# A change to a kernel

A Trainium2 kernel in Tile. Each change is traced through the code before it is run; then its result is given, and at the end why.

## The inputs

From the reference program:

~~~python
kernel_name = 'mk_pixart_resid_d1_seqx_r4_b2ca75'
~~~

The reference program's inputs, by name, type and shape:

~~~text
x: float32 [2, 1024, 256]
cond_1024: float32 [2, 256]
ctx_1024: float32 [2, 77, 256]
L0_xcond_attn1_wq: float32 [256, 1024]
L0_xcond_attn1_wk: float32 [256, 1024]
L0_xcond_attn1_wv: float32 [256, 1024]
L0_xcond_attn1_wo: float32 [1024, 256]
L0_xcond_attn1_bo: float32 [256]
L0_xcond_attn2_wq: float32 [256, 1024]
L0_xcond_attn2_wk: float32 [256, 1024]
L0_xcond_attn2_wv: float32 [256, 1024]
L0_xcond_attn2_wo: float32 [1024, 256]
L0_xcond_attn2_bo: float32 [256]
L0_xcond_ff_w1: float32 [256, 2048]
L0_xcond_ff_b1: float32 [2048]
L0_xcond_ff_w2: float32 [1024, 256]
L0_xcond_ff_b2: float32 [256]
L0_xcond_norm1_w: float32 [256, 512]
L0_xcond_norm1_b: float32 [512]
L0_xcond_norm2_w: float32 [256, 512]
L0_xcond_norm2_b: float32 [512]
L0_xcond_norm3_w: float32 [256, 512]
L0_xcond_norm3_b: float32 [512]
L0_ffn_w1: float32 [1024, 256]
L0_ffn_b1: float32 [1024]
L0_ffn_w2: float32 [256, 1024]
L0_ffn_b2: float32 [256]
~~~

## The kernel

This version passes the check below. Parts that the changes do not touch are left out, as marked.

~~~python
from contextlib import ExitStack
import concourse.bass as bass
import concourse.tile as tile
from concourse import mybir
from concourse.masks import make_identity
from concourse._compat import with_exitstack
FP = mybir.dt.float32
BF = mybir.dt.bfloat16
AF = mybir.ActivationFunctionType
ALU = mybir.AluOpType
AX = mybir.AxisListType
ET = mybir.EngineType
P = 128
B, S, D = 2, 1024, 256
CTX = 77
H, DH = 16, 64
NP = H // 2
INNER = H * DH
DFF = 4 * D
F = 1024
NT = B * S // P
TB = S // P
DC = D // P
EPS = 1e-5
QSCALE = 1.0 / DH ** 0.5
MAGIC = 12582912.0
@with_exitstack
def block_kernel(ctx: ExitStack, tc: tile.TileContext, a: dict, out: bass.AP):
    nc = tc.nc
    PSUM = bass.MemoryType.PSUM
    def g(name):
        return a["L0_" + name]
    ps2 = ctx.enter_context(tc.tile_pool(name="ps2", bufs=2, space=PSUM))
    small_banks = ExitStack()
    def small_pools():
        nonlocal small_banks
        small_banks = ctx.enter_context(ExitStack())
        return [
            small_banks.enter_context(tc.tile_pool(name=n, bufs=2, space=PSUM))
            for n in ("pst", "psa")
        ]
    pst, psa = small_pools()
    def two_banks(name):
        return ps2.tile([P, 1024], FP, tag="s", name=name)
    def bank_t(shape=(P, 512), dt=FP, name="t"):
        return pst.tile(list(shape), dt, tag="t", name=name)
# ... lines 47 to 137 stand in the diff
    def stats(src, blocks):
        n = len(blocks)
        st = small.tile([P, n, 6], FP, tag="st", name="st")
        mv = small.tile([P, n, 2], FP, tag="mv", name="mv")
        rstd = small.tile([P, n], FP, tag="rstd", name="rstd")
        for i, t in enumerate(blocks):
            nc.vector.bn_stats(st[:, i, :], src[:, t, :])
            nc.vector.bn_aggr(mv[:, i, :], st[:, i, :])
        nc.vector.tensor_scalar_add(rstd, mv[:, :, 1], EPS)
        rsqrt(rstd, rstd)
        return mv, rstd
    def normed(dst, src, mv, rstd, i):
        nc.vector.tensor_scalar(
            dst, src, mv[:, i, 0:1], rstd[:, i : i + 1], ALU.subtract, ALU.mult
        )
    def adaln(n, b, xnpool):
        blocks = list(range(b * TB, (b + 1) * TB))
        mv, rstd = stats(r_sb, blocks)
        hT = hpool.tile([P, DC, S], FP, tag="hT", name=f"h{n}T_{b}")
        for half in range(2):
            xn = xnpool.tile([P, 4, D], FP, tag="xn", name=f"xn_{n}_{b}_{half}")
            for i in range(4):
                k = 4 * half + i
                normed(xn[:, i, :], r_sb[:, blocks[k], :], mv, rstd, k)
            for c in range(DC):
                pt = bank_t(name="pt_ln")
                for i in range(4):
                    nc.tensor.transpose(
                        pt[:, i * P : (i + 1) * P], xn[:, i, c * P : (c + 1) * P], ident
                    )
                nc.scalar.activation(
                    hT[:, c, half * 512 : (half + 1) * 512],
                    pt,
                    AF.Identity,
                    bias=scsh[:, n, 1, c, b : b + 1],
                    scale=scsh[:, n, 0, c, b : b + 1],
                )
        return hT
# ... lines 176 to 213 stand in the diff
                )
            o = held[at][:, half * 512 : (half + 1) * 512]
            if which == "q":
                nc.scalar.mul(o, pp, QSCALE)
            else:
                nc.scalar.copy(o, pp)
        def values(b, grp, t):
            if t == 0:
                vs[b, grp] = p2.tile([P, TB, 2 * P], FP, tag="v", name="v")
            pp = piece_bank("pv1")
            for i in range(2):
                for c in range(DC):
# ... lines 226 to 232 stand in the diff
            nc.scalar.copy(
                vs[b, grp][:, t : t + 2, :], pp.rearrange("p (t d) -> p t d", d=256)
            )
        def back_to_tokens(b, grp, t):
            aT = aTs[b, grp]
            po = piece_bank("po")
            for i in range(2):
                for pp in range(2):
# ... lines 241 to 247 stand in the diff
            rv = r_sb[:, b * TB + t : b * TB + t + 2, :]
            nc.vector.tensor_tensor(rv, po.rearrange("p (t d) -> p t d", d=D), rv, ALU.add)
        def place(u):
            return u // (2 * NP), u // 2 % NP, u % 2
        def scores(u, kb):
            b, pair, qh = place(u)
            sc = two_banks("sc")
            for j in range(2):
                rows = slice(j * DH, (j + 1) * DH)
                nc.tensor.matmul(
                    sc[:, j * 512 : (j + 1) * 512],
                    lhsT=kTs[b, pair][rows, kb * P : (kb + 1) * P],
                    rhs=qTs[b, pair][rows, qh * 512 : (qh + 1) * 512],
                    start=True,
                    stop=True,
                )
            sT[u, kb] = p3.tile([P, 1024], FP, tag="sT", name="sT")
            return sc
        def running_max(u, kb, sc):
            if kb == 1:
                maccs[u] = p2.tile([P, 1024], FP, tag="macc", name="macc")
            if kb:
                old = sT[u, 0] if kb == 1 else maccs[u]
                nc.vector.tensor_tensor(maccs[u], old, sc, ALU.max)
        def max_transposed(u):
            mt = two_banks("mt")
            for i in range(8):
                at = slice(i * P, (i + 1) * P)
                nc.tensor.transpose(mt[:, at], maccs[u][:, at], ident)
            mcols[u] = small.tile([P, 8], FP, tag="mcol", name="mcol")
            nc.vector.tensor_reduce(
                mcols[u], mt.rearrange("q (n k) -> q n k", k=P), AX.X, ALU.max
            )
            del maccs[u]
        def max_everywhere(u):
            mbs[u] = psx.tile([P, 1024], FP, tag="mb", name="mb")
            for i in range(8):
                nc.tensor.transpose(
                    mbs[u][:, i * P : (i + 1) * P],
                    mcols[u][:, i : i + 1].to_broadcast([P, P]),
                    ident,
                )
        def shifted(u, kb):
            nc.vector.tensor_tensor(sT[u, kb], sT[u, kb], mbs[u], ALU.subtract)
# ... lines 292 to 297 stand in the diff
                old = sT[u, 0] if kb == 1 else paccs[u]
                nc.gpsimd.tensor_tensor(paccs[u], old, t, ALU.add)
        def times_v(u, kb):
            b, pair, qh = place(u)
            if kb == 0:
                pavs[u] = psx.tile([P, 512], FP, tag="av", name="pav")
            for j in range(2):
                at = pair % 2 * P + j * DH
                nc.tensor.matmul(
                    pavs[u][j * DH : (j + 1) * DH, :],
                    lhsT=vs[b, pair // 2][:, kb, at : at + DH],
                    rhs=sT[u, kb][:, j * 512 : (j + 1) * 512],
                    start=(kb == 0),
                    stop=(kb == TB - 1),
                )
            del sT[u, kb]
        def home(u):
            b, pair, qh = place(u)
            return aTs[b, pair // 2][:, pair % 2, qh * 512 : (qh + 1) * 512]
        def evacuated(u):
            b, pair, qh = place(u)
# ... lines 319 to 355 stand in the diff
                nc.scalar.copy(sT[v, kb], sc)
            v = slot // SLOTS - 1 if q else slot // SLOTS - 2
            old = [(v, 2 * ((q - 1) % SLOTS) + i) for i in range(2)] if 0 <= v < NU else []
            for at in old:
                shifted(*at)
                exponential(*at)
            for v, kb, sc in new:
                running_max(v, kb, sc)
# ... lines 364 to 384 stand in the diff
    wq2 = load_in("xcond_attn2_wq")
    wo2 = load_out("xcond_attn2_wo")
    ffw1 = []
    for c in range(DC):
        t = wring2.tile([P, 2 * DFF], FP, tag="w", name=f"ffw1_{c}")
        nc.sync.dma_start(out=t, in_=g("xcond_ff_w1")[c * P : (c + 1) * P, :])
        ffw1.append(t)
    ffw2 = wring2.tile([P, DFF // P, D], FP, tag="w", name="ffw2")
    nc.sync.dma_start(out=ffw2, in_=g("xcond_ff_w2").rearrange("(c p) n -> p c n", p=P))
    w1raw = wring.tile([P, F // P, D], FP, tag="w", name="w1raw")
    nc.sync.dma_start(out=w1raw, in_=g("ffn_w1").rearrange("(c p) d -> p c d", p=P))
    w2raw = wring.tile([P, DC, F], FP, tag="w", name="w2raw")
    nc.sync.dma_start(out=w2raw, in_=g("ffn_w2").rearrange("(c p) f -> p c f", p=P))
    h2T = []
    with tc.tile_pool(name="cross1", bufs=1) as c1, tc.tile_pool(name="cross2", bufs=2) as c2:
        cT = c1.tile([P, DC, B, CTX], FP, name="cT")
        for b in range(B):
            pt = bank_t(name="pt_c")
            for c in range(DC):
                nc.tensor.transpose(
                    pt[:, c * P : c * P + CTX], ctx_sb[:, b, c * P : (c + 1) * P], ident[:CTX, :CTX]
                )
            nc.vector.tensor_copy(
                cT[:, :, b, :], pt[:, : DC * P].rearrange("p (c k) -> p c k", k=P)[:, :, :CTX]
            )
        k2T = c1.tile([P, NP, B, CTX], FP, name="k2T")
        for pair in range(NP):
            pp = bank_a("pk2")
            for c in range(DC):
                nc.tensor.matmul(
                    pp[:, : B * CTX],
                    lhsT=wk2[:, c, pair * P : (pair + 1) * P],
                    rhs=cT[:, c, :, :].rearrange("p b k -> p (b k)"),
                    start=(c == 0),
                    stop=(c == DC - 1),
                )
            nc.vector.tensor_copy(
                k2T[:, pair, :, :].rearrange("p b k -> p (b k)"), pp[:, : B * CTX]
            )
        v2 = c1.tile([CTX, B, INNER], FP, name="v2")
        for b in range(B):
            for half in range(2):
                pp = bank_a("pv2")
                for c in range(DC):
                    nc.tensor.matmul(
                        pp[:CTX, :],
                        lhsT=cT[:, c, b, :],
                        rhs=wv2[:, c, half * 512 : (half + 1) * 512],
                        start=(c == 0),
                        stop=(c == DC - 1),
                    )
                nc.vector.tensor_copy(v2[:, b, half * 512 : (half + 1) * 512], pp[:CTX, :])
        for b in range(B):
            h2T.append(adaln(1, b, xnpool))
            add_row(r_sb, b, bo2)
        def cross_softmax(q2T, b, j, q0):
            rows = slice(j * DH, (j + 1) * DH)
            sc = two_banks("sc2")
            for pair in range(NP):
                nc.tensor.matmul(
                    sc[:, pair * P : pair * P + CTX],
                    lhsT=q2T[rows, pair, q0 : q0 + P],
                    rhs=k2T[rows, pair, b, :],
                    start=True,
                    stop=True,
                )
            sv = sc.rearrange("p (h k) -> p h k", k=P)[:, :, :CTX]
            m = small.tile([P, NP], FP, tag="m8", name="m8", bufs=3)
            nc.vector.tensor_reduce(m, sv, AX.X, ALU.max)
            pr = c2.tile([P, NP, CTX], FP, tag="pr2", name="pr2", bufs=3)
            nc.vector.tensor_tensor(
                pr, sv, m.unsqueeze(2).to_broadcast([P, NP, CTX]), ALU.subtract
            )
            nc.scalar.activation(pr, pr, AF.Exp)
            tot = small.tile([P, NP], FP, tag="t8", name="t8", bufs=3)
            nc.vector.tensor_reduce(tot, pr, AX.X, ALU.add)
            nc.vector.reciprocal(tot, tot)
            nc.gpsimd.tensor_tensor(
                pr, pr, tot.unsqueeze(2).to_broadcast([P, NP, CTX]), ALU.mult
            )
            return pr
        def cross_transposed(pr, pT, col):
            for half in range(2):
                pt = bank_t(name="pt_p2")
                for i in range(4):
                    nc.tensor.transpose(
                        pt[:CTX, i * P : (i + 1) * P], pr[:, 4 * half + i, :], ident
                    )
                nc.scalar.copy(
                    pT[:, 4 * half : 4 * half + 4, col : col + P],
                    pt[:CTX, :].rearrange("p (k q) -> p k q", q=P),
                )
        def cross_out(b, qh, pTs, aT):
            for pair in range(NP):
                pav = bank_a("pav2")
                for j in range(2):
                    at = pair * P + j * DH
                    nc.tensor.matmul(
                        pav[j * DH : (j + 1) * DH, :],
                        lhsT=v2[:, b, at : at + DH],
                        rhs=pTs[j][:, pair, :],
# ... lines 486 to 488 left out
                nc.vector.tensor_copy(aT[:, pair, :], pav)
            for t in range(0, 4, 2):
                po = bank_a("po2")
                for i in range(2):
                    for pair in range(NP):
                        nc.tensor.matmul(
                            po[:, i * D : (i + 1) * D],
                            lhsT=aT[:, pair, (t + i) * P : (t + i + 1) * P],
                            rhs=wo2[:, pair, :],
                            start=(pair == 0),
                            stop=(pair == NP - 1),
                        )
                at = b * TB + qh * 4 + t
                rv = r_sb[:, at : at + 2, :]
                nc.vector.tensor_tensor(
                    rv, po.rearrange("p (t d) -> p t d", d=D), rv, ALU.add
                )
        late = []
        for b in range(B):
            for qh in range(2):
                q2T = c1.tile([P, NP, 512], FP, tag="q2T", name="q2T")
                for pair in range(NP):
                    pp = bank_a("pq2")
                    for c in range(DC):
                        nc.tensor.matmul(
                            pp,
                            lhsT=wq2[:, c, pair * P : (pair + 1) * P],
                            rhs=h2T[b][:, c, qh * 512 : (qh + 1) * 512],
                            start=(c == 0),
                            stop=(c == DC - 1),
                        )
                    if pair % 2:
                        nc.scalar.mul(q2T[:, pair, :], pp, QSCALE)
                    else:
                        nc.vector.tensor_scalar_mul(q2T[:, pair, :], pp, QSCALE)
                aT = c1.tile([P, NP, 512], FP, tag="aT2", name="aT2")
                pTs = [
                    c2.tile([CTX, NP, 512], FP, tag="pT2", name=f"pT2_{j}") for j in range(2)
                ]
                for qb in range(4):
                    for j in range(2):
# ... lines 530 to 534 left out
                        late.append(step)
                        if len(late) > 2:
                            late.pop(0)()
# ... lines 538 to 540 left out
    for b in range(B):
        h3T.append(adaln(2, b, xnpool))
        add_row(r_sb, b, ffb2)
    w1T = fpool.tile([P, DC, F], BF, name="w1T")
    w2T = fpool.tile([P, F // P, D], BF, name="w2T")
    with tc.tile_pool(name="glu", bufs=2) as gp:
        def ternary(raw, name):
            flat = raw.rearrange("p c n -> p (c n)")
            part = small.tile([P, 1], FP, tag="wpart", name="wpart")
            nc.vector.tensor_reduce(part, flat, AX.X, ALU.add, apply_absolute_value=True)
            pm = bank_a("pm")
            nc.tensor.matmul(pm[:, 0:1], lhsT=ones, rhs=part, start=True, stop=True)
            sw = fpool.tile([P, 1], FP, name="sw_" + name)
            nc.vector.tensor_scalar(sw, pm[:, 0:1], 1.0 / (F * D), 1e-5, ALU.mult, ALU.max)
            inv = small.tile([P, 1], FP, tag="winv", name="winv")
            nc.vector.reciprocal(inv, sw)
            nc.vector.tensor_scalar(flat, flat, inv, 1.0, ALU.mult, ALU.min)
            nc.vector.tensor_scalar(flat, flat, -1.0, MAGIC, ALU.max, ALU.add)
            wq = gp.tile([P, F * D // P], BF, tag="wq", name="wq_" + name)
            nc.vector.tensor_scalar(wq, flat, MAGIC, None, ALU.subtract)
            return wq, sw
        wq, sw1 = ternary(w1raw, "w1")
        for c in range(DC):
            pt = bank_t((P, F // P, P), BF, "pt_w1")
            for f in range(F // P):
                at = f * D + c * P
                nc.tensor.transpose(pt[:, f, :], wq[:, at : at + P], ident_bf)
            nc.vector.tensor_copy(w1T[:, c, :], pt.rearrange("p f q -> p (f q)"))
        wq, sw2 = ternary(w2raw, "w2")
        for half in range(2):
            pt = bank_t((P, 4, D), BF, "pt_w2")
            for i in range(4):
                for c in range(DC):
                    at = c * F + (4 * half + i) * P
                    nc.tensor.transpose(pt[:, i, c * P : (c + 1) * P], wq[:, at : at + P], ident_bf)
            nc.vector.tensor_copy(w2T[:, 4 * half : 4 * half + 4, :], pt)
        def glu_out(t0, gT):
            for t in range(0, 4, 2):
                po = bank_a("po3")
                for i in range(2):
                    for f in range(DFF // P):
                        nc.tensor.matmul(
                            po[:, i * D : (i + 1) * D],
# ... lines 584 to 588 left out
                rv = r_sb[:, t0 + t : t0 + t + 2, :]
                xw = gp.tile([P, 2, D], FP, tag="xw", name="xw")
                nc.sync.dma_start(out=xw, in_=xv[:, t0 + t : t0 + t + 2, :])
                nc.vector.tensor_tensor(
                    rv, po.rearrange("p (t d) -> p t d", d=D), rv, ALU.add
                )
                nc.gpsimd.tensor_tensor(rv, xw, rv, ALU.add)
        last = None
        for b in range(B):
            for half in range(2):
                gT = gp.tile([P, DFF // P, 512], FP, tag="gT", name="gT")
                for f in range(DFF // P):
                    pu = two_banks("pu")
                    for k in range(2):
                        for c in range(DC):
                            at = k * DFF + f * P
                            nc.tensor.matmul(
                                pu[:, k * 512 : (k + 1) * 512],
                                lhsT=ffw1[c][:, at : at + P],
                                rhs=h3T[b][:, c, half * 512 : (half + 1) * 512],
                                start=(c == 0),
                                stop=(c == DC - 1),
                            )
                    ge = gp.tile([P, 512], FP, tag="ge", name="ge", bufs=3)
                    nc.scalar.activation(
                        ge, pu[:, 512:], AF.Gelu, bias=vecT[:, 20 + f : 21 + f]
                    )
                    nc.vector.scalar_tensor_tensor(
                        gT[:, f, :], pu[:, :512], vecT[:, 12 + f : 13 + f], ge, ALU.add, ALU.mult
# ... lines 618 to 620 left out
                last = (b * TB + half * 4, gT)
        glu_out(*last)
    mid_stack.close()
    x_sb = r_sb
    with tc.tile_pool(name="q1", bufs=1) as q1, tc.tile_pool(name="q2", bufs=2) as q2:
        def scales(ssq, am, width, sw, name):
            rms = q1.tile([P, NT], FP, name="rms_" + name)
            qs = q1.tile([P, NT], FP, name="qs_" + name)
            inv = q1.tile([P, NT], FP, name="inv_" + name)
            nc.vector.tensor_scalar(rms, ssq, 1.0 / width, EPS, ALU.mult, ALU.add)
            rsqrt(rms, rms)
            nc.vector.tensor_tensor(am, am, rms, ALU.mult)
            nc.vector.tensor_scalar_max(am, am, 1e-5)
            nc.vector.reciprocal(qs, am)
            nc.vector.tensor_scalar_mul(qs, qs, 127.0)
            nc.vector.tensor_scalar(inv, am, 1.0 / 127.0, sw, ALU.mult, ALU.mult)
            return rms, qs, inv
        def quantised_T(src, n, t, rms, qs):
            tmp = q2.tile([P, n * P], FP, tag=f"tmp{n}", name="tmp")
            nc.vector.tensor_scalar(
                tmp, src, rms[:, t : t + 1], qs[:, t : t + 1], ALU.mult, ALU.mult
# ... lines 642 to 644 left out
            nc.vector.tensor_scalar(
                qi.rearrange("p n q -> p (n q)"), tmp, MAGIC, MAGIC, ALU.add, ALU.subtract
            )
            pt = bank_t((P, n, P), BF, "pt_q")
            for i in range(n):
                nc.tensor.transpose(pt[:, i, :], qi[:, i, :], ident_bf)
            qT = q2.tile([P, n, P], BF, tag=f"qT{n}", name="qT")
            nc.scalar.copy(qT, pt)
            return qT
        ssq1 = q1.tile([P, NT], FP, name="ssq1")
        am1 = q1.tile([P, NT], FP, name="am1")
        ssq2 = q1.tile([P, NT], FP, name="ssq2")
        am2 = q1.tile([P, NT], FP, name="am2")
        hg = q1.tile([P, NT, F], FP, name="hg")
        def measure(src, width, ssq, am, t):
            sq = q1.tile([P, F], BF, tag="sq", name="sq")
            nc.scalar.activation(sq[:, :width], src, AF.Square, accum_out=ssq[:, t : t + 1])
            nc.vector.tensor_reduce(
                am[:, t : t + 1], src, AX.X, ALU.max, apply_absolute_value=True
            )
        z = q1.tile([P, NT, D], FP, name="z")
        mv, rstd = stats(x_sb, list(range(NT)))
        for t in range(NT):
            normed(z[:, t, :], x_sb[:, t, :], mv, rstd, t)
            measure(z[:, t, :], D, ssq1, am1, t)
        for b in range(B):
            add_row(x_sb, b, qb2)
        rms, qs, inv = scales(ssq1, am1, D, sw1, "1")
        nextT = quantised_T(z[:, 0, :], DC, 0, rms, qs)
        for t in range(NT):
            zT = nextT
            if t + 1 < NT:
                nextT = quantised_T(z[:, t + 1, :], DC, t + 1, rms, qs)
            pu = two_banks("pu1")
            for half in range(2):
                for c in range(DC):
                    nc.tensor.matmul(
                        pu[:, half * 512 : (half + 1) * 512],
                        lhsT=zT[:, c, :],
                        rhs=w1T[:, c, half * 512 : (half + 1) * 512],
                        start=(c == 0),
                        stop=(c == DC - 1),
                    )
            hv = hg[:, t, :]
            nc.vector.scalar_tensor_tensor(
                hv, pu, inv[:, t : t + 1], qb1, ALU.mult, ALU.add
            )
            nc.scalar.activation(hv, hv, AF.Gelu)
            measure(hv, F, ssq2, am2, t)
        rms, qs, inv = scales(ssq2, am2, F, sw2, "2")
        ov = out.rearrange("b (t p) d -> p (b t) d", p=P)
        nextT = quantised_T(hg[:, 0, :], F // P, 0, rms, qs)
        for t in range(NT):
            hqT = nextT
            if t + 1 < NT:
                nextT = quantised_T(hg[:, t + 1, :], F // P, t + 1, rms, qs)
            po = bank_a("po4")
            for f in range(F // P):
                nc.tensor.matmul(
                    po[:, :D],
# ... lines 705 to 707 left out
                    stop=(f == F // P - 1),
                )
            nc.vector.scalar_tensor_tensor(
                x_sb[:, t, :], po[:, :D], inv[:, t : t + 1], x_sb[:, t, :], ALU.mult, ALU.add
# ... lines 712 to 718 left out
_INS = (["x", "cond_1024", "ctx_1024"] + ["L0_xcond_" + n for n in _X]
        + ["L0_ffn_w1", "L0_ffn_b1", "L0_ffn_w2", "L0_ffn_b2"])
def kernel(**inputs):
# ... lines 722 to 734 left out
    o = nc.dram_tensor("out_0_dram", (B, S, D), FP, kind="ExternalOutput").ap()
# ... lines 736 to 739 left out
~~~

## The check

Each version is built for the chip and then run in the instruction-level simulator with its race detector on. The run must end, and the outputs must be finite and agree with the reference within bounds. A version can fail by a data race, a semaphore race, a deadlock, NaN or inf, wrong values, a read of memory that it has not written, or a refusal by the build. The simulator fills memory that was never written with NaN and refuses most reads of bytes that still belong to an earlier tile. Tile gives a tile its slot at its first write; tiles of one tag take their slots in the order in which the code first writes them, while other ready work may be reordered; a deadlock over slots is found when the kernel is built.

## Change 1, to the kernel above

~~~diff
--- before.py
+++ after.py
@@ -47,91 +47,22 @@
     def bank_a(name="acc"):
         return psa.tile([P, 512], FP, tag="a", name=name)
     const = ctx.enter_context(tc.tile_pool(name="const", bufs=1))
-    wring = ctx.enter_context(tc.tile_pool(name="wring", bufs=4))
     small = ctx.enter_context(tc.tile_pool(name="small", bufs=2))
     hpool = ctx.enter_context(tc.tile_pool(name="hT", bufs=2))
     r_sb = const.tile([P, NT, D], FP, name="r_sb")
     xv = a["x"].rearrange("b (t p) d -> p (b t) d", p=P)
-    x_stack = ExitStack()
-    xpool = x_stack.enter_context(tc.tile_pool(name="x0", bufs=1))
-    xnpool = x_stack.enter_context(tc.tile_pool(name="xn0", bufs=2))
-    x_in = xpool.tile([P, NT, D], FP, name="x_in")
-    for i in range(0, NT, 4):
-        nc.sync.dma_start(out=x_in[:, i : i + 4, :], in_=xv[:, i : i + 4, :])
-    NV = 32
-    start_stack = ExitStack()
     ident = const.tile([P, P], FP, name="ident")
     make_identity(nc, ident)
     ident_bf = const.tile([P, P], BF, name="ident_bf")
-    nc.vector.tensor_copy(ident_bf, ident)
     ones = const.tile([P, P], FP, name="ones")
     nc.gpsimd.memset(ones, 1.0)
+    NV = 32
     vecT = const.tile([P, NV], FP, name="vecT")
     scsh = const.tile([P, 3, 2, DC, B], FP, name="scsh")
-    start = start_stack.enter_context(tc.tile_pool(name="start", bufs=1))
-    vec = start.tile([NV, P], FP, name="vec")
-    for n in range(3):
-        nc.sync.dma_start(
-            out=vec[4 * n : 4 * n + 4, :],
-            in_=g(f"xcond_norm{n + 1}_b").rearrange("(o p) -> o p", p=P),
-        )
-    nc.sync.dma_start(out=vec[12:28, :], in_=g("xcond_ff_b1").rearrange("(o p) -> o p", p=P))
-    for c in range(DC):
-        nc.sync.dma_start(
-            out=vec[28 + B * c : 28 + B * (c + 1), :], in_=a["cond_1024"][:, c * P : (c + 1) * P]
-        )
-    nw = start.tile([P, 3, DC, 2 * D], FP, name="nw")
-    for n in range(3):
-        nc.sync.dma_start(
-            out=nw[:, n, :, :], in_=g(f"xcond_norm{n + 1}_w").rearrange("(c p) f -> p c f", p=P)
-        )
-    def load_in(name):
-        t = wring.tile([P, DC, INNER], FP, tag="w", name="w_" + name)
-        nc.sync.dma_start(out=t, in_=g(name).rearrange("(c p) n -> p c n", p=P))
-        return t
-    def load_out(name):
-        t = wring.tile([P, NP, D], FP, tag="w", name="w_" + name)
-        nc.sync.dma_start(out=t, in_=g(name).rearrange("(c p) n -> p c n", p=P))
-        return t
-    wv1 = load_in("xcond_attn1_wv")
-    wq1 = load_in("xcond_attn1_wq")
-    wk1 = load_in("xcond_attn1_wk")
-    wo1 = load_out("xcond_attn1_wo")
     def load_row(name, n):
         t = const.tile([P, n], FP, name="row_" + name)
         nc.sync.dma_start(out=t, in_=g(name).partition_broadcast(P))
         return t
-    bo1 = load_row("xcond_attn1_bo", D)
-    bo2 = load_row("xcond_attn2_bo", D)
-    ffb2 = load_row("xcond_ff_b2", D)
-    qb1 = load_row("ffn_b1", F)
-    qb2 = load_row("ffn_b2", D)
-    ctx_sb = const.tile([CTX, B, D], FP, name="ctx_sb")
-    nc.sync.dma_start(out=ctx_sb, in_=a["ctx_1024"].rearrange("b k d -> k b d"))
-    pv = bank_t(name="pv")
-    nc.tensor.transpose(pv[:, :NV], vec, ident[:NV, :NV])
-    nc.vector.tensor_copy(vecT, pv[:, :NV])
-    pe = bank_a("pe")
-    for n in range(3):
-        for oc in range(4):
-            at = (n * 4 + oc) * B
-            for c in range(DC):
-                nc.tensor.matmul(
-                    pe[:, at : at + B],
-                    lhsT=nw[:, n, c, oc * P : (oc + 1) * P],
-                    rhs=vecT[:, 28 + B * c : 28 + B * (c + 1)],
-                    start=(c == 0),
-                    stop=(c == DC - 1),
-                )
-    nc.vector.tensor_tensor(
-        scsh.rearrange("p n s c b -> p (n s c) b"),
-        pe[:, : 12 * B].rearrange("p (o b) -> p o b", b=B),
-        vecT[:, 0:12].unsqueeze(2).to_broadcast([P, 12, B]),
-        ALU.add,
-    )
-    for n in range(3):
-        nc.vector.tensor_scalar_add(scsh[:, n, 0, :, :], scsh[:, n, 0, :, :], 1.0)
-    start_stack.close()
     def rsqrt(dst, src):
         nc.scalar.sqrt(dst, src)
         nc.vector.reciprocal(dst, dst)
@@ -176,38 +107,99 @@
     def add_row(dst, b, row):
         v = dst[:, b * TB : (b + 1) * TB, :]
         nc.gpsimd.tensor_tensor(v, v, row.unsqueeze(1).to_broadcast([P, TB, D]), ALU.add)
-    h1T = []
-    for b in range(B):
-        blocks = list(range(b * TB, (b + 1) * TB))
-        mv, rstd = stats(x_in, blocks)
-        for i, t in enumerate(blocks):
-            normed(r_sb[:, t, :], x_in[:, t, :], mv, rstd, i)
-        h1T.append(adaln(0, b, xnpool))
-        add_row(r_sb, b, bo1)
-    x_stack.close()
     NU = B * NP * 2
     SLOTS = TB // 2
     LAG = 6
     small_banks.close()
-    with tc.tile_pool(name="self1", bufs=1) as p1, tc.tile_pool(
-        name="self2", bufs=2
-    ) as p2, tc.tile_pool(name="self3", bufs=14) as p3, tc.tile_pool(
-        name="psx", bufs=1, space=PSUM
-    ) as psx, tc.manual_schedule(engines={ET.PE, ET.DVE, ET.Activation, ET.Pool}):
+    with ExitStack() as sa:
+        p1 = sa.enter_context(tc.tile_pool(name="self1", bufs=1))
+        p2 = sa.enter_context(tc.tile_pool(name="self2", bufs=2))
+        p3 = sa.enter_context(tc.tile_pool(name="self3", bufs=14))
+        xnp = sa.enter_context(tc.tile_pool(name="xn1", bufs=2))
+        psx = sa.enter_context(tc.tile_pool(name="psx", bufs=1, space=PSUM))
+        sa.enter_context(
+            tc.manual_schedule(engines={ET.PE, ET.DVE, ET.Activation, ET.Pool})
+        )
         qTs, kTs, vs, aTs, pavs, mcols, mbs = {}, {}, {}, {}, {}, {}, {}
-        sT, maccs, paccs = {}, {}, {}
+        sT, maccs, paccs, rinvs, tots = {}, {}, {}, {}, {}
+        wqs, wks, wvs, wos = {}, {}, {}, {}
+        def load_pair(n):
+            at = n % NP * P
+            for held, w in ((wks, "wk"), (wqs, "wq")):
+                held[n] = p2.tile([P, DC, P], FP, tag=w, name=w)
+                nc.sync.dma_start(
+                    out=held[n],
+                    in_=g("xcond_attn1_" + w).rearrange("(c p) n -> p c n", p=P)[
+                        :, :, at : at + P
+                    ],
+                )
+        def load_wv(n):
+            at = n % (NP // 2) * 256
+            wvs[n] = p2.tile([P, DC, 256], FP, tag="wv", name="wv")
+            nc.sync.dma_start(
+                out=wvs[n],
+                in_=g("xcond_attn1_wv").rearrange("(c p) n -> p c n", p=P)[:, :, at : at + 256],
+            )
+        def load_wo(n):
+            at = n % (NP // 2) * 2
+            wos[n] = p2.tile([P, 2, D], FP, tag="wo", name="wo")
+            nc.sync.dma_start(
+                out=wos[n],
+                in_=g("xcond_attn1_wo").rearrange("(c p) n -> p c n", p=P)[:, at : at + 2, :],
+            )
+        vec = p1.tile([NV, P], FP, name="vec")
+        nw = p1.tile([P, 3, DC, 2 * D], FP, name="nw")
+        for n in range(3):
+            nc.scalar.dma_start(
+                out=vec[4 * n : 4 * n + 4, :],
+                in_=g(f"xcond_norm{n + 1}_b").rearrange("(o p) -> o p", p=P),
+            )
+        for c in range(DC):
+            nc.scalar.dma_start(
+                out=vec[28 + B * c : 28 + B * (c + 1), :],
+                in_=a["cond_1024"][:, c * P : (c + 1) * P],
+            )
+        nc.scalar.dma_start(
+            out=vec[12:28, :], in_=g("xcond_ff_b1").rearrange("(o p) -> o p", p=P)
+        )
+        def load_x(t, n):
+            nc.sync.dma_start(out=r_sb[:, t : t + n, :], in_=xv[:, t : t + n, :])
+        def load_nw(n):
+            nc.sync.dma_start(
+                out=nw[:, n, :, :], in_=g(f"xcond_norm{n + 1}_w").rearrange("(c p) f -> p c f", p=P)
+            )
+        load_x(0, 2)
+        load_x(2, 2)
+        load_nw(0)
+        load_x(4, 4)
+        load_pair(0)
+        load_wv(0)
+        load_x(8, 4)
+        load_x(12, 4)
+        load_pair(1)
+        bo1 = load_row("xcond_attn1_bo", D)
+        load_nw(1)
+        load_nw(2)
+        load_wo(0)
+        bo2 = load_row("xcond_attn2_bo", D)
+        ffb2 = load_row("xcond_ff_b2", D)
+        qb1 = load_row("ffn_b1", F)
+        qb2 = load_row("ffn_b2", D)
+        ctx_sb = const.tile([CTX, B, D], FP, name="ctx_sb")
+        nc.sync.dma_start(out=ctx_sb, in_=a["ctx_1024"].rearrange("b k d -> k b d"))
         def piece_bank(name):
             return psx.tile([P, 512], FP, tag="f", name=name)
         def project(b, pair, which, half):
-            held, w = (qTs, wq1) if which == "q" else (kTs, wk1)
+            held, w = (qTs, wqs) if which == "q" else (kTs, wks)
             at = (b, pair)
+            w = w[b * NP + pair]
             if half == 0:
                 held[at] = p2.tile([P, S], FP, tag=which + "T", name=which + "T")
             pp = piece_bank("pp")
             for c in range(DC):
                 nc.tensor.matmul(
                     pp,
-                    lhsT=w[:, c, pair * P : (pair + 1) * P],
+                    lhsT=w[:, c, :],
                     rhs=h1T[b][:, c, half * 512 : (half + 1) * 512],
                     start=(c == 0),
                     stop=(c == DC - 1),
@@ -226,7 +218,7 @@
                     nc.tensor.matmul(
                         pp[:, i * 256 : (i + 1) * 256],
                         lhsT=h1T[b][:, c, (t + i) * P : (t + i + 1) * P],
-                        rhs=wv1[:, c, grp * 256 : (grp + 1) * 256],
+                        rhs=wvs[b * NP // 2 + grp][:, c, :],
                         start=(c == 0),
                         stop=(c == DC - 1),
                     )
@@ -241,7 +233,7 @@
                     nc.tensor.matmul(
                         po[:, i * D : (i + 1) * D],
                         lhsT=aT[:, pp, (t + i) * P : (t + i + 1) * P],
-                        rhs=wo1[:, 2 * grp + pp, :],
+                        rhs=wos[b * NP // 2 + grp][:, pp, :],
                         start=(pp == 0),
                         stop=(pp == 1),
                     )
@@ -292,6 +284,8 @@
         def exponential(u, kb):
             t = sT[u, kb]
             nc.scalar.activation(t, t, AF.Exp)
+            if u == NU - 1:
+                return
             if kb == 1:
                 paccs[u] = p2.tile([P, 1024], FP, tag="pacc", name="pacc")
             if kb:
@@ -319,37 +313,139 @@
             if pair % 2 == 0 and qh == 0:
                 aTs[b, pair // 2] = p2.tile([P, 2, S], FP, tag="aT", name="aT")
             nc.scalar.copy(home(u), pavs.pop(u))
-        def normalised(u):
-            tot = two_banks("tot")
+        def sums_by_ones(tot, src, start, stop):
             for j in range(2):
                 nc.tensor.matmul(
                     tot[j * DH : (j + 1) * DH, :512],
                     lhsT=ones[:, :DH],
-                    rhs=paccs[u][:, j * 512 : (j + 1) * 512],
-                    start=True,
-                    stop=True,
-                )
-            rinv = p1.tile([P, 512], FP, tag="rinv", name="rinv")
-            nc.vector.reciprocal(rinv, tot[:, :512])
-            nc.gpsimd.tensor_tensor(home(u), home(u), rinv, ALU.mult)
-            del paccs[u]
-        pieces = {}
-        for n in range(B * NP // 2):
+                    rhs=src[:, j * 512 : (j + 1) * 512],
+                    start=start,
+                    stop=stop,
+                )
+        def summed(u):
+            if u in paccs:
+                tots[u] = two_banks("tot")
+                sums_by_ones(tots[u], paccs.pop(u), True, True)
+            rinvs[u] = p1.tile([P, 512], FP, tag="rinv", name="rinv")
+            nc.scalar.copy(rinvs[u], tots.pop(u)[:, :512])
+        def inverted(u, part):
+            at = slice(part * P, (part + 1) * P)
+            nc.vector.reciprocal(rinvs[u][:, at], rinvs[u][:, at])
+        def normalised(u):
+            nc.gpsimd.tensor_tensor(home(u), home(u), rinvs.pop(u), ALU.mult)
+        h1T, mvs, rws, xns = {}, {}, {}, {}
+        def first_stats(b, half):
+            st = small.tile([P, 4, 6], FP, tag="st4", name="st")
+            mv = mvs[b, half] = small.tile([P, 4, 2], FP, tag="mv4", name="mv", bufs=4)
+            rw = rws[b, half] = small.tile([P, 3, 4], FP, tag="rw4", name="rw", bufs=4)
+            for i in range(4):
+                nc.vector.bn_stats(st[:, i, :], r_sb[:, b * TB + 4 * half + i, :])
+                nc.vector.bn_aggr(mv[:, i, :], st[:, i, :])
+            nc.vector.tensor_scalar(rw[:, 0, :], mv[:, :, 1], 1.0 + EPS, EPS * EPS, ALU.mult, ALU.add)
+            nc.vector.tensor_scalar_add(rw[:, 1, :], mv[:, :, 1], EPS)
+            rsqrt(rw[:, :2, :], rw[:, :2, :])
+        def first_xn(b, half, on_act):
+            xn = xns[b, half] = xnp.tile([P, 4, D], FP, tag="xn", name="xn")
+            mv, rw = mvs[b, half], rws[b, half]
+            if on_act:
+                nc.vector.scalar_tensor_tensor(
+                    rw[:, 2, :], mv[:, :, 0], -1.0, rw[:, 0, :], ALU.mult, ALU.mult
+                )
+            for i in range(4):
+                src = r_sb[:, b * TB + 4 * half + i, :]
+                if on_act:
+                    nc.scalar.activation(
+                        xn[:, i, :], src, AF.Identity,
+                        bias=rw[:, 2, i : i + 1], scale=rw[:, 0, i : i + 1],
+                    )
+                else:
+                    normed(xn[:, i, :], src, mv, rw[:, 0, :], i)
+        def first_T(b, half, c):
+            if b not in h1T:
+                h1T[b] = hpool.tile([P, DC, S], FP, tag="hT", name=f"h1T_{b}")
+            pt = psx.tile([P, 512], FP, tag="av", name="pt_ln")
+            for i in range(4):
+                nc.tensor.transpose(
+                    pt[:, i * P : (i + 1) * P], xns[b, half][:, i, c * P : (c + 1) * P], ident
+                )
+            nc.scalar.activation(
+                h1T[b][:, c, half * 512 : (half + 1) * 512],
+                pt,
+                AF.Identity,
+                bias=scsh[:, 0, 1, c, b : b + 1],
+                scale=scsh[:, 0, 0, c, b : b + 1],
+            )
+        def first_y(b, half):
+            for i in range(4):
+                v = r_sb[:, b * TB + 4 * half + i, :]
+                nc.gpsimd.tensor_scalar(
+                    v, v, mvs[b, half][:, i, 0:1], rws[b, half][:, 1, i : i + 1],
+                    ALU.subtract, ALU.mult,
+                )
+        def shift_scale(n):
+            pe = psx.tile([P, 512], FP, tag="av", name="pe")
+            for oc in range(4):
+                for c in range(DC):
+                    nc.tensor.matmul(
+                        pe[:, oc * B : (oc + 1) * B],
+                        lhsT=nw[:, n, c, oc * P : (oc + 1) * P],
+                        rhs=vecT[:, 28 + B * c : 28 + B * (c + 1)],
+                        start=(c == 0),
+                        stop=(c == DC - 1),
+                    )
+            nc.vector.tensor_tensor(
+                scsh[:, n, :, :, :].rearrange("p s c b -> p (s c) b"),
+                pe[:, : 4 * B].rearrange("p (o b) -> p o b", b=B),
+                vecT[:, 4 * n : 4 * n + 4].unsqueeze(2).to_broadcast([P, 4, B]),
+                ALU.add,
+            )
+            nc.vector.tensor_scalar_add(scsh[:, n, 0, :, :], scsh[:, n, 0, :, :], 1.0)
+        pieces, extras = {}, {}
+        NG = B * NP // 2
+        for n in range(NG):
             b, grp = n // (NP // 2), n % (NP // 2)
             at = 4 * SLOTS * n
             for k in range(4):
                 which, half = "kq"[k // 2], k % 2
                 pieces[at + k if n else at + 4 + k] = (project, b, 2 * grp + 1, which, half)
-                pieces[at + 4 * SLOTS + 7 + k] = (back_to_tokens, b, grp, 2 * k)
+                pieces[at + 25 + k if n < NG - 1 else at + (20, 21, 23, 24)[k]] = (
+                    back_to_tokens, b, grp, 2 * k
+                )
                 if n:
-                    pieces[at - 5 + k] = (project, b, 2 * grp, which, half)
-                pieces[at + (0, 4, 5, 6)[k] - 1 + (k > 0) if n else at + k] = (
-                    values, b, grp, 2 * k
-                )
-        for k in range(4):
-            project(0, 0, "kq"[k // 2], k % 2)
+                    pieces[at + ((-9, -8, -3, -2) if n > 1 else (-8, -7, -3, -2))[k]] = (project, b, 2 * grp, which, half)
+                pieces[at + (-1, 4, 5, 6)[k] if n else at + k] = (values, b, grp, 2 * k)
+            if n + 1 < NG:
+                extras.setdefault(at + 1, []).append((load_pair, 2 * n + 2))
+                extras.setdefault(at + 2, []).append((load_wv, n + 1))
+                extras.setdefault(at + 8, []).append((load_pair, 2 * n + 3))
+                extras.setdefault(at + 12, []).append((load_wo, n + 1))
+        extras[0] = [(first_stats, 1, 0), (project, 0, 0, "k", 1)]
+        extras[1].insert(0, (project, 0, 0, "q", 1))
+        extras[1] += [(first_stats, 1, 1), (first_xn, 1, 0, False)]
+        extras[2] += [(first_y, 1, 0), (first_T, 1, 0, 0), (first_T, 1, 0, 1)]
+        extras[3] = [(first_xn, 1, 1, False), (first_y, 1, 1), (first_T, 1, 1, 0),
+                     (first_T, 1, 1, 1), (add_row, r_sb, 1, bo1)]
+        extras[4] = [(shift_scale, 1)]
+        extras[5] = [(shift_scale, 2)]
+        pv = psx.tile([P, 512], FP, tag="f", name="pv")
+        nc.tensor.transpose(pv[:, :NV], vec, ident[:NV, :NV])
+        nc.vector.tensor_copy(vecT, pv[:, :NV])
+        first_stats(0, 0)
+        first_xn(0, 0, True)
+        first_y(0, 0)
+        first_stats(0, 1)
+        shift_scale(0)
+        first_T(0, 0, 0)
+        first_T(0, 0, 1)
+        first_xn(0, 1, False)
+        first_y(0, 1)
+        project(0, 0, "k", 0)
+        first_T(0, 1, 0)
+        project(0, 0, "q", 0)
+        first_T(0, 1, 1)
+        add_row(r_sb, 0, bo1)
         NS = NU * SLOTS
-        for slot in range(NS + 4 * SLOTS):
+        for slot in range(NS + 12):
             u, q = slot // SLOTS, slot % SLOTS
             new = [(u, 2 * q + i, scores(u, 2 * q + i)) for i in range(2)] if slot < NS else []
             for v, kb, sc in new:
@@ -364,21 +460,54 @@
             w, k = (slot - LAG) // SLOTS, (slot - LAG) % SLOTS
             if 0 <= w < NU:
                 for i in range(2):
+                    if w == NU - 1:
+                        if not k and not i:
+                            tots[w] = two_banks("tot")
+                        sums_by_ones(tots[w], sT[w, 2 * k + i], k + i == 0, k == SLOTS - 1 and i == 1)
                     times_v(w, 2 * k + i)
                 if k == SLOTS - 1:
                     evacuated(w)
             if q == 0 and 0 <= u - 1 < NU:
                 max_transposed(u - 1)
-            if q == 2 and 0 <= u - 2 < NU:
-                normalised(u - 2)
+            if slot == NS + 5:
+                summed(NU - 1)
+                for part in range(4):
+                    inverted(NU - 1, part)
+                normalised(NU - 1)
+            elif q == 2 and 0 <= u - 2 < NU - 1:
+                summed(u - 2)
+                inverted(u - 2, 0)
+            elif q == 3 and 0 <= u - 2 < NU - 1:
+                inverted(u - 2, 1)
+                if u - 2 == NU - 2:
+                    for part in range(2, 4):
+                        inverted(u - 2, part)
+                    normalised(u - 2)
+            elif q == 0 and 0 <= u - 3 < NU - 2:
+                inverted(u - 3, 2)
+                inverted(u - 3, 3)
+                normalised(u - 3)
+            for job in extras.pop(slot, []):
+                job[0](*job[1:])
             if slot in pieces:
                 pieces[slot][0](*pieces[slot][1:])
             if q == 0 and 0 <= u - 1 < NU:
                 max_everywhere(u - 1)
+        assert not extras and max(pieces) < NS + 12
     pst, psa = small_pools()
     fpool = ctx.enter_context(tc.tile_pool(name="ffn", bufs=1))
     mid_stack = ExitStack()
     xnpool = mid_stack.enter_context(tc.tile_pool(name="xn", bufs=2))
+    wring = mid_stack.enter_context(tc.tile_pool(name="wring", bufs=4))
+    nc.vector.tensor_copy(ident_bf, ident)
+    def load_in(name):
+        t = wring.tile([P, DC, INNER], FP, tag="w", name="w_" + name)
+        nc.sync.dma_start(out=t, in_=g(name).rearrange("(c p) n -> p c n", p=P))
+        return t
+    def load_out(name):
+        t = wring.tile([P, NP, D], FP, tag="w", name="w_" + name)
+        nc.sync.dma_start(out=t, in_=g(name).rearrange("(c p) n -> p c n", p=P))
+        return t
     wring2 = mid_stack.enter_context(tc.tile_pool(name="wring2", bufs=3))
     wk2 = load_in("xcond_attn2_wk")
     wv2 = load_in("xcond_attn2_wv")
~~~

### Trace

**1. Hunks in order.**
- Setup: `wring`, `x0`, `xn0`, `start` pools and their loads go; `ident_bf` copy moves late.
- `h1T` prologue goes; the self-attention block becomes an ExitStack with a new pool `xn1`. `vec` and `nw` go in `p1`; tags `wk`, `wq`, `wv`, `wo` (two slots each) in `p2`. Input x is loaded straight into `r_sb`.
- `project`, `values`, `back_to_tokens` index `wks/wqs/wvs/wos`.
- `exponential` returns early for unit NU-1.
- `normalised` is split into `summed`, `inverted`, `normalised`; `first_*`, `shift_scale`, new `pieces` and `extras` tables.
- Slot loop: NS+12 trips, a sum by matmul for the last unit, a new elif chain.
- Tail: `wring`, `load_in`, `load_out` move into `mid_stack`.

**2. Space.** Bytes per partition inside the block:
- `p1`: 512+12288+2048 = 14848.
- `p2`: 2·(1024+1024+2048+2048+4096+4096+8192+4096+4096+8192) = 77824.
- `p3`: 57344. `xn1`: 8192. `hT`: 16384.
- `const`: 16384+512+256+512+128+96+8192+2048 = 28128.
- `small`: about 2 KiB.

The sum is about 204900 against 212992 (the roughly 208 KiB that the Trainium skill's SBUF page leaves usable). It fits by some 8 KB. PSUM: ps2 takes 4 banks; psx takes `f` 1, `av` 1, `mb` 2. That is eight, and `pst`/`psa` are closed first.

**3. Is the first norm still the same function?** Formerly r=(x-m)/sqrt(v+e), then normalised again: factor 1/sqrt(v/(v+e)+e). The product is 1/sqrt(v(1+e)+e²), which is `mv[:, :, 1], 1.0 + EPS, EPS * EPS`. `rw[:, 1, :]` holds 1/sqrt(v+e) for `first_y`. On ACT, the bias is -m·rw0 and the scale rw0. The algebra agrees.

**4. Is r_sb overwritten too soon?** Batch 0: `first_stats(0,0)`, `first_xn(0,0)`, then `first_y(0,0)`; the same order holds for half 1, and `add_row` comes last. Batch 1: stats in slots 0 and 1, xn in 1 and 3, y in 2 and 3, and `(add_row, r_sb, 1, bo1)` closes slot 3. Readers stand before the in-place writers, so tracked dependencies order them. The first `back_to_tokens` comes at slot 25.

**5. vec, nw, scsh.** Rows 0:12, 12:28 and 28:32 of `vec` are all loaded before the `pv` transpose. `shift_scale(0)` precedes `first_T`; n=1,2 run in slots 4 and 5, and their reader `adaln` comes after the block. Four (s c) columns match four `oc` groups. Each group's two matmuls are consecutive, so a later start flag clearing bits in that bank harms no open sum.

**6. Tag `av`, one slot.** Users: `pe`, `pt_ln` through slot 3, `pe` in slots 4 and 5, then `pavs` from slot LAG=6 (unit 0) through 9. Each is evacuated before the next one's first write in code order. Tag `f` likewise alternates fill and evacuation.

**7. Prologue projections.** `project(0,0,"k",0)` stands after both `c` halves of `first_T(0,0,·)`. kT half 1 is made in slot 0, while kb=4 is first scored in slot 2. qT half 1 is made in slot 1, while unit 1 starts at slot 4. `extras[1].insert(0, ...)` puts the q projection ahead of `load_pair(2)`, which reuses pair 0's weights. Both halves of `h1T[0]` are complete before `values` at slot 0.

**8. Pieces, by hand.** n=0: values 0–3, odd pair 4–7. n=1 (at=16): even pair at 8, 9, 13, 14, value at 15, odd 16–19, values 20–22. n=2 (at=32): even pair at 23, 24, 29, 30, value at 31. Tokens of n=0 fall at 25–28. No slot is claimed twice. Last, n=7 (at=112): odd 112–115, values 116–118, tokens of n=6 at 121–124, own tokens at 132, 133, 135, 136; NS=128, so below 140. kT for pair 4 is first written at slot 23; pair 2's last scores are in slot 23 too, emitted earlier.

**9. Weight rotation.** `load_pair(2n+2)` at at+1 reuses pair 2n, last projected at at-2 (n>0). `load_pair(2n+3)` at at+8 reuses pair 2n+1, done at at+3, or 7 for n=0. `load_wv(n+1)` at at+2 reuses n-1, done by at-10.

`load_wo(n+1)` at at+12 reuses wo of n-1. For n=1 that is slot 28: `extras.pop(slot, [])` runs before `pieces[28]`, which is `back_to_tokens(0,0,6)`, reading wo 0. So the third tile's DMA is written in code ahead of the first tile's last read. Can that close a cycle? The DMA is on `nc.sync`, outside `engines={ET.PE, ET.DVE, ET.Activation, ET.Pool}`. A release depends on all accessors, so the DMA waits for that PE read. That read needs wo 0, aT and bank `f`, none produced by this DMA or by a later SP load; the next SP load is slot 33's. The wait resolves, and wo 2 is wanted only at slot 57. The edge exists but forms no ring.

**10. Normalisation, ordinary unit u.** pacc is complete at slot 4u+8; `evacuated` at 4u+9; `summed` and part 0 at 4u+10; part 1 at 4u+11; parts 2 and 3 plus the multiply at 4u+12. The single `rinv` slot is next written at 4u+14. Tokens of group n begin at 16n+25, after unit 4n+3 is normalised at 16n+24. All four parts are inverted before the multiply.

**11. The last two units.** Unit 30: `summed` at 130, parts 1–3 and multiply at 131. Unit 31: `tots[31]` is created at 130 (k=0), its matmuls run in 130–133, and start is true only for k+i==0. The j halves cover partitions 0–63 and 64–127, different quadrants, so the second start leaves the first sum alone; `pavs` lies in another bank. At 130 `tots[30]` takes ps2's other slot; `mt` of 128 has been reduced and no scores follow. At 133 sum, evacuation, copy, reciprocal and multiply follow in order. Tokens 132/133 read qh=0 (units 28, 30); 135/136 read qh=1. `paccs` lacks 31, so the branch skips the pacc sum. sT tiles are read by the sum before `del sT[u, kb]`.

**12. sT count.** Slots s-6 to s hold two each: fourteen, equal to `bufs=14`.

**13. Operands.** `nc.gpsimd.tensor_scalar` touches only SBUF, with two fp32 [P,1] scalars. The rinv copy reads PSUM on ACT; the reciprocal is SBUF on DVE. The Trainium skill does not say more on that Pool form.

**14. Tail.** `wring` gets wk2, wv2, wq2, wo2, then w1raw and w2raw wait for wk2 and wv2 to be released, in cross-attention code that needs neither. `mid_stack.close()` follows `ternary` and `glu_out`. `ident_bf` is written before its first user.

**15. Weighing.** No certain fault stands. The riskiest new access is the `load_wo` write of step 9, closed by the release's dependence on the `rhs=wos[...]` read and by SP standing outside the manual engines; were it to fail, it would be a build deadlock. The forecast is a pass.

Verdict before the run: it passes the check (chance of passing: 82 in 100).

### Result

The version passed the check. It also gave the right result on a Trainium2 chip.

## Why change 1 passed

A near version read memory that it had not written, or went out of bounds:

~~~text
RuntimeError: Attempt to read data for sbuf tensor qT_507 (id: 69) accessed memory that's uninitialized
~~~

From that version to this one:

~~~diff
--- before.py
+++ after.py
@@ -413,5 +413,5 @@
                 )
                 if n:
-                    pieces[at + (-9, -8, -3, -2)[k]] = (project, b, 2 * grp, which, half)
+                    pieces[at + ((-9, -8, -3, -2) if n > 1 else (-8, -7, -3, -2))[k]] = (project, b, 2 * grp, which, half)
                 pieces[at + (-1, 4, 5, 6)[k] if n else at + k] = (values, b, grp, 2 * k)
             if n + 1 < NG:
~~~

The tightest place is the `pieces` table: a dict holding one job per slot, in which a later assignment silently replaces an earlier one. That rule comes from the code.

Group 0 puts its odd pair at `at + 4 + k`, slots 4 to 7, so slot 7 holds `(project, 0, 1, "q", 1)`. Group 1 has at=16. The near version's -9 gives 16-9 = 7, so `(project, 0, 2, "k", 0)` replaces it. For pair 1 the `half == 0` call at slot 6 still creates the qT tile and fills columns 0 to 511; nothing fills 512 to 1023. `scores` for unit 3 (pair 1, qh=1, slots 12 to 15) reads that half as `rhs`. The message, uninitialised bytes in `qT_507`, fits; it names no pair, so pair 1 is likely.

This version's `(-8, -7, -3, -2)` for n=1 gives 8, 9, 13, 14, all free. For n > 1, 16n-9 is slot 7 of the preceding group, whose odd pair takes 0 to 3 and values 4 to 6, so -9 is free there. The assert tests `not extras and max(pieces) < NS + 12`, so it would not see a replaced job.

The trace in hindsight. The forecast was right. Step 8 decided it: it listed group 0's odd pair at "4–7", group 1's even pair at "8, 9, 13, 14", and closed with "No slot is claimed twice", all of which recount. Step 15 instead ranked the `load_wo` write of step 9 as riskiest; the near run's fault was the slot collision. Step 9 rested partly on how the builder treats SP outside the manual engines, and step 13 left the Pool `tensor_scalar` form to an unstated rule. The build and simulator pass settle the slot cycle; the right result on the chip settles that the Pool form runs there.

To carry over. When a change reschedules jobs through a dict keyed by slot, list the keys of the first groups separately from the steady ones. A special first group can collide with a uniform offset, and the overwritten job leaves half a tile unwritten.
